# A change to a kernel

A Trainium2 kernel in Tile for eight cores. Each change is traced through the code before it is run; then its result is given, and at the end why.

## The inputs

From the reference program:

~~~python
kernel_name = 'mk_adaln_ffn_d1_seqx_r8_6dcb56'
~~~

The reference program's inputs, by name, type and shape, before any split over the cores:

~~~text
x: bfloat16 [16, 128, 256]
cond_2048: bfloat16 [16, 256]
L0_cond_ada_w: bfloat16 [256, 1536]
L0_cond_ada_b: bfloat16 [1536]
L0_cond_qkv_w: bfloat16 [256, 6144]
L0_cond_qkv_b: bfloat16 [6144]
L0_cond_out_w: bfloat16 [2048, 256]
L0_cond_out_b: bfloat16 [256]
L0_cond_ffn_w1: bfloat16 [256, 1024]
L0_cond_ffn_b1: bfloat16 [1024]
L0_cond_ffn_w2: bfloat16 [1024, 256]
L0_cond_ffn_b2: bfloat16 [256]
L0_ffn_router_w: bfloat16 [16, 256]
L0_ffn_w_gate: bfloat16 [16, 256, 176]
L0_ffn_w_up: bfloat16 [16, 256, 176]
L0_ffn_w_down: bfloat16 [16, 176, 256]
L0_ffn_sh_gate: bfloat16 [256, 704]
L0_ffn_sh_up: bfloat16 [256, 704]
L0_ffn_sh_down: bfloat16 [704, 256]
L0_ffn_sh_gate_w: bfloat16 [256, 1]
~~~

## The kernel

This version passes the check below.

~~~python
from concourse import mybir
from concourse.masks import make_identity
F32 = mybir.dt.float32
BF = mybir.dt.bfloat16
ACT = mybir.ActivationFunctionType
ALU = mybir.AluOpType
AX = mybir.AxisListType
B8 = ("core_a", "core_b", "hbm")
def input_shard_spec():
    return {"x": (B8, None, None), "cond_2048": (B8, None)}
def kernel(tc, ins, outs):
    nc = tc.nc
    out = outs[0]
    mult, add, sub = ALU.mult, ALU.add, ALU.subtract
    SC = 128 ** -0.5
    with (
        tc.sbuf_pool(name="cst", bufs=1) as cst,
        tc.sbuf_pool(name="wk", bufs=2) as wk,
        tc.psum_pool(name="ps", bufs=2) as ps,
    ):
        junk = cst.tile([128, 256], BF, name="junk")
        nc.vector.memset(junk[:], 0.25)
        ident = cst.tile([128, 128], BF, name="ident")
        make_identity(nc, ident[:])
        ones = cst.tile([1, 128], BF, name="ones")
        nc.gpsimd.memset(ones[:], 1.0)
        mhalf = cst.tile([128, 2], F32, name="mhalf")
        nc.gpsimd.memset(mhalf[:], -0.5)
        def load(shape, src, name, eng=nc.sync):
            t = cst.tile(shape, BF, name=name)
            eng.dma_start(out=t[:], in_=src)
            return t
        def row(src):
            return src.rearrange("(o f) -> o f", o=1)
        aw = ins["L0_cond_ada_w"].rearrange("(p k) n -> p k n", k=2)
        qw = ins["L0_cond_qkv_w"].rearrange("(p k) n -> p k n", k=2)
        ow = ins["L0_cond_out_w"].rearrange("(h p) f -> p h f", p=128)
        qkvw = [[None] * 3 for _ in range(4)]
        def load_qkv(g, j):
            c = j * 2048 + g * 512
            qkvw[g][j] = load([128, 2, 512], qw[:, :, c:c + 512], f"qkvw{g}_{j}")
        x_sb = load([128, 2, 256], ins["x"].rearrange("b t f -> t b f"), "x_sb")
        rowsC2 = load([2, 256], ins["cond_2048"][:, :], "rowsC2", nc.scalar)
        rowsA = load([6, 256], ins["L0_cond_ada_b"].rearrange("(c f) -> c f", f=256), "rowsA", nc.scalar)
        rowsB = load([48, 128], ins["L0_cond_qkv_b"].rearrange("(c f) -> c f", f=128), "rowsB", nc.gpsimd)
        rowsF = load([8, 128], ins["L0_cond_ffn_b1"].rearrange("(c f) -> c f", f=128), "rowsF", nc.gpsimd)
        rowO = load([1, 256], row(ins["L0_cond_out_b"]), "rowO", nc.gpsimd)
        rowF2 = load([1, 256], row(ins["L0_cond_ffn_b2"]), "rowF2", nc.gpsimd)
        abv = ins["L0_cond_ada_b"].rearrange("(o a g f) -> o a g f", o=1, a=2, g=3)
        rowsE = load([1, 2, 256], abv[:, :, 2, :], "rowsE", nc.gpsimd)
        rowsR = load([16, 256], ins["L0_ffn_router_w"][:, :], "rowsR", nc.gpsimd)
        rowG = load([1, 256], ins["L0_ffn_sh_gate_w"].rearrange("f o -> o f"), "rowG", nc.gpsimd)
        adaw1 = load([128, 2, 512], aw[:, :, 0:512], "adaw1")
        for g in range(2):
            for j in range(3):
                load_qkv(g, j)
        outw = [load([128, 4, 256], ow[:, 0:4, :], "outw0")]
        load_qkv(2, 0)
        load_qkv(2, 1)
        outw.append(load([128, 4, 256], ow[:, 4:8, :], "outw1"))
        load_qkv(2, 2)
        load_qkv(3, 0)
        load_qkv(3, 1)
        adaw2 = load([128, 2, 1024], aw[:, :, 512:1536], "adaw2")
        load_qkv(3, 2)
        outw.append(load([128, 4, 256], ow[:, 8:12, :], "outw2"))
        outw.append(load([128, 4, 256], ow[:, 12:16, :], "outw3"))
        w1 = load([128, 2, 1024], ins["L0_cond_ffn_w1"].rearrange("(p k) n -> p k n", k=2), "w1")
        w2 = load([128, 8, 256], ins["L0_cond_ffn_w2"].rearrange("(m p) f -> p m f", p=128), "w2")
        shg = load([128, 2, 704], ins["L0_ffn_sh_gate"].rearrange("(p k) n -> p k n", k=2), "shg")
        shu = load([128, 2, 704], ins["L0_ffn_sh_up"].rearrange("(p k) n -> p k n", k=2), "shu")
        shd = load([128, 5, 256], ins["L0_ffn_sh_down"][0:640, :].rearrange("(m p) f -> p m f", p=128), "shd")
        shd2 = load([64, 256], ins["L0_ffn_sh_down"][640:704, :], "shd2")
        wgr = ins["L0_ffn_w_gate"].rearrange("e (p k) i -> p e k i", k=2)
        wur = ins["L0_ffn_w_up"].rearrange("e (p k) i -> p e k i", k=2)
        wg = [load([128, 16, 176], wgr[:, :, k, :], f"wg{k}") for k in range(2)]
        wu = [load([128, 16, 176], wur[:, :, k, :], f"wu{k}") for k in range(2)]
        wd = load([128, 22, 256], ins["L0_ffn_w_down"].rearrange("e (j m) f -> (e j) m f", m=22), "wd")
        def mm(out_, lhsT, rhs, start, stop):
            return nc.tensor.matmul(out_, lhsT=lhsT, rhs=rhs, start=start, stop=stop)
        def warm(n):
            for _ in range(n):
                pw = ps.tile([128, 256], F32, name="pw", tag="mm")
                mm(pw[:], junk[:, 0:128], junk[:], True, True)
        colA = cst.tile([128, 2, 2], BF, name="colA")
        abc = cst.tile([128, 2, 6], F32, name="abc")
        adac = [None] * 6
        def cond_cols():
            pA = ps.tile([128, 2, 2], BF, name="pA", tag="tp")
            for k in range(2):
                nc.tensor.transpose(pA[:, k, :], rowsC2[:, k::2], ident[0:2, 0:2])
            nc.vector.tensor_copy(colA[:], pA[:])
        def bias_cols():
            pA = ps.tile([128, 2, 6], BF, name="pA6", tag="tp")
            for k in range(2):
                nc.tensor.transpose(pA[:, k, :], rowsA[:, k::2], ident[0:6, 0:6])
            nc.vector.tensor_copy(abc[:], pA[:])
        def ada_cols(c, w, base):
            pc = ps.tile([128, 2, 2], F32, name="pc", tag="tp")
            for k in range(2):
                for kk in range(2):
                    mm(pc[:, k, :], w[:, kk, base + k:base + 256:2], colA[:, kk, :], kk == 0, kk == 1)
            t = cst.tile([128, 2, 2], F32, name=f"adac{c}")
            adac[c] = t
            nc.vector.scalar_tensor_tensor(
                out=t[:], in0=pc[:], scalar=1.0 if c in (1, 4) else 0.0,
                in1=abc[:, :, c:c + 1].to_broadcast([128, 2, 2]), op0=add, op1=add)
        def rstd(srcs, name):
            n = len(srcs)
            mv = cst.tile([128, n, 2], F32, name=f"mv{name}")
            rs = cst.tile([128, n], F32, name=f"rs{name}")
            ve = cst.tile([128, n], F32, name=f"ve{name}")
            sts = []
            for i, src in enumerate(srcs):
                st = wk.tile([128, 6], F32, name="st")
                nc.vector.bn_stats(out=st[:], in_=src)
                sts.append(st)
            for i, st in enumerate(sts):
                nc.vector.bn_aggr(out=mv[:, i, :], in_=st[:])
            nc.vector.tensor_scalar(out=ve[:], in0=mv[:, :, 1], scalar1=1e-6, scalar2=None, op0=add)
            nc.gpsimd.tensor_tensor(out=rs[:], in0=ve[:], in1=mhalf[:, 0:n], op=ALU.pow)
            return mv, rs
        def centre(src, mv, rs, i):
            xn = wk.tile([128, 256], BF, name="xn")
            nc.vector.tensor_scalar(out=xn[:], in0=src, scalar1=mv[:, i, 0:1], scalar2=rs[:, i:i + 1], op0=sub,
                                    op1=mult)
            return xn
        def turn(xn, dst, cs, csc, b):
            pt = ps.tile([128, 2, 128], BF, name="ptx", tag="tp")
            for k in range(2):
                nc.tensor.transpose(pt[:, k, :], xn[:, k::2], ident[:])
            nc.vector.tensor_scalar(
                out=dst[:, 0, b, :], in0=pt[:, 0, :], scalar1=adac[csc][:, 0, b:b + 1],
                scalar2=adac[cs][:, 0, b:b + 1], op0=mult, op1=add)
            nc.scalar.activation(dst[:, 1, b, :], pt[:, 1, :], ACT.Identity, bias=adac[cs][:, 1, b:b + 1],
                                 scale=adac[csc][:, 1, b:b + 1])
        x1T = cst.tile([128, 2, 2, 128], BF, name="x1T")
        colB = cst.tile([128, 56], F32, name="colB")
        sq = cst.tile([128, 16], F32, name="sq")
        def qkv_bias():
            pB = ps.tile([128, 56], BF, name="pB", tag="tp")
            nc.tensor.transpose(pB[:, 0:48], rowsB[:], ident[0:48, 0:48])
            nc.tensor.transpose(pB[:, 48:56], rowsF[:], ident[0:8, 0:8])
            nc.vector.tensor_scalar(out=sq[:], in0=pB[:, 0:16], scalar1=SC, scalar2=None, op0=mult)
            nc.vector.tensor_copy(colB[:], pB[:])
        acc = []
        def start_acc():
            for b in range(2):
                a = ps.tile([128, 256], F32, name=f"acc{b}", tag=f"acc{b}", bufs=1)
                mm(a[:], ones[:], rowO[:], True, False)
                acc.append(a)
        qT = [wk.tile([128, 4, 2, 128], BF, name="qT", bufs=4) for _ in range(4)]
        kT = [wk.tile([128, 4, 2, 128], BF, name="kT", bufs=4) for _ in range(4)]
        V = [[wk.tile([128, 512], BF, name="V", bufs=8) for _ in range(2)] for _ in range(4)]
        def qk(g, which, h2):
            w = qkvw[g][0 if which == "q" else 1]
            dst = (qT if which == "q" else kT)[g]
            pq = ps.tile([128, 2, 256], F32, name="pq", tag="mm")
            for i in range(2):
                for k in range(2):
                    c = (h2 + i) * 128
                    mm(pq[:, i, :], w[:, k, c:c + 128], x1T[:, k, :, :], k == 0, k == 1)
            if which == "q":
                for i in range(2):
                    h = g * 4 + h2 + i
                    nc.scalar.activation(dst[:, h2 + i, :, :].rearrange("p b t -> p (b t)"), pq[:, i, :],
                                         ACT.Identity, bias=sq[:, h:h + 1], scale=SC)
            else:
                h0 = 16 + g * 4 + h2
                nc.vector.tensor_tensor(
                    out=dst[:, h2:h2 + 2, :, :].rearrange("p h b t -> p h (b t)"), in0=pq[:],
                    in1=colB[:, h0:h0 + 2].unsqueeze(2).to_broadcast([128, 2, 256]), op=add)
        def evac(dst, src, on_act):
            if on_act:
                nc.scalar.copy(dst, src)
            else:
                nc.vector.tensor_copy(dst, src)
        def val(g, b, on_act=True):
            pv = ps.tile([128, 512], F32, name="pv", tag="mm")
            for k in range(2):
                mm(pv[:], x1T[:, k, b, :], qkvw[g][2][:, k, :], k == 0, k == 1)
            evac(V[g][b][:], pv[:], on_act)
        gates = cst.tile([128, 2, 2, 256], F32, name="gates")
        rwT = cst.tile([128, 2, 17], BF, name="rwT")
        class Unit:
            def __init__(self, g, b):
                self.g, self.b = g, b
            def S(self):
                self.s = ps.tile([128, 4, 128], F32, name="S", tag="s")
                for i in range(4):
                    mm(self.s[:, i, :], qT[self.g][:, i, self.b, :], kT[self.g][:, i, self.b, :], True, True)
                self.nm = wk.tile([128, 4], F32, name="nm", bufs=3)
                nc.vector.tensor_reduce(out=self.nm[:], in_=self.s[:], axis=AX.X, op=ALU.max, negate=True)
                self.p = wk.tile([128, 4, 128], BF, name="P", bufs=3)
                self.zs = wk.tile([128, 4], F32, name="zs", bufs=3)
            def X(self, i0, i1):
                for i in range(i0, i1):
                    nc.scalar.activation(self.p[:, i, :], self.s[:, i, :], ACT.Exp, bias=self.nm[:, i:i + 1],
                                         scale=1.0, accum_out=self.zs[:, i:i + 1])
            def N(self, on_dve=False):
                rz = wk.tile([128, 4], F32, name="rz", bufs=3)
                nc.vector.reciprocal(rz[:], self.zs[:])
                self.pn = wk.tile([128, 4, 128], BF, name="Pn", bufs=3)
                if on_dve:
                    for i in range(4):
                        nc.vector.tensor_scalar(out=self.pn[:, i, :], in0=self.p[:, i, :], scalar1=rz[:, i:i + 1],
                                                scalar2=None, op0=mult)
                else:
                    nc.gpsimd.tensor_tensor(out=self.pn[:], in0=self.p[:],
                                            in1=rz[:].unsqueeze(2).to_broadcast([128, 4, 128]), op=mult)
            def F(self):
                pt = ps.tile([128, 4, 128], BF, name="pt", tag="tp")
                for i in range(4):
                    nc.tensor.transpose(pt[:, i, :], self.pn[:, i, :], ident[:])
                self.pT = wk.tile([128, 4, 128], BF, name="PT", bufs=3)
                nc.vector.tensor_copy(self.pT[:], pt[:])
            def V(self):
                po = ps.tile([128, 4, 128], F32, name="po", tag="tp")
                for i in range(4):
                    mm(po[:, i, :], V[self.g][self.b][:, i * 128:(i + 1) * 128], self.pT[:, i, :], True, True)
                self.oT = wk.tile([128, 4, 128], BF, name="OT", bufs=3)
                nc.vector.tensor_tensor(
                    out=self.oT[:], in0=po[:],
                    in1=colB[:, 32 + self.g * 4:36 + self.g * 4].unsqueeze(2).to_broadcast([128, 4, 128]), op=add)
            def P(self):
                for i in range(4):
                    mm(acc[self.b][:], self.oT[:, i, :], outw[self.g][:, i, :], False, self.g == 3 and i == 3)
        def gate(gi):
            c = (0, 768)[gi]
            pg = ps.tile([128, 2, 256], F32, name="pg", tag="mm")
            for b in range(2):
                for kk in range(2):
                    mm(pg[:, b, :], colA[:, kk, b:b + 1].to_broadcast([128, 128]), adaw2[:, kk, c:c + 256],
                       kk == 0, False)
                mm(pg[:, b, :], ones[:], rowsE[:, gi, :], False, True)
            evac(gates[:, gi, :, :], pg[:], gi == 0)
        sel = cst.tile([16, 16, 8], BF, name="sel")
        def router_cols():
            nc.gpsimd.tensor_copy(sel[:], ident[0:16, 0:16].unsqueeze(2).to_broadcast([16, 16, 8]))
            pC = ps.tile([128, 2, 18], BF, name="pC", tag="tp")
            for k in range(2):
                nc.tensor.transpose(pC[:, k, 0:16], rowsR[:, k::2], ident[0:16, 0:16])
                nc.tensor.transpose(pC[:, k, 16:17], rowG[:, k::2], ident[0:1, 0:1])
            nc.vector.tensor_copy(rwT[:], pC[:, :, 0:17])
        x2T = cst.tile([128, 2, 2, 128], BF, name="x2T")
        hT = cst.tile([128, 2, 2, 128], BF, name="hT")
        xr = [cst.tile([128, 256], F32, name=f"xr{b}") for b in range(2)]
        xn2, h1T, acc2, hb = [None] * 2, [None] * 2, [None] * 2, [None] * 2
        Cb, sg, cT = [None] * 2, [None] * 2, [None] * 2
        sacc, f1 = [None] * 2, [None] * 2
        stat2 = [None] * 2
        def residual(b):
            t1 = wk.tile([128, 256], F32, name="t1")
            nc.vector.tensor_tensor(out=t1[:], in0=acc[b][:], in1=gates[:, 0, b, :], op=mult)
            nc.vector.tensor_tensor(out=xr[b][:], in0=t1[:], in1=x_sb[:, b, :], op=add)
            stat2[b] = rstd([xr[b][:]], f"2{b}")
        def centre2(b):
            xn2[b] = centre(xr[b][:], stat2[b][0], stat2[b][1], 0)
        def ffn1(b, mh):
            if mh == 0:
                h1T[b] = wk.tile([128, 8, 128], BF, name="h1T")
                acc2[b] = ps.tile([128, 256], F32, name="acc2", tag=f"acc{b}", bufs=1)
                mm(acc2[b][:], ones[:], rowF2[:], True, False)
            pf = ps.tile([128, 4, 128], F32, name="pf", tag="mm")
            for i in range(4):
                m = mh * 4 + i
                for k in range(2):
                    mm(pf[:, i, :], w1[:, k, m * 128:(m + 1) * 128], x2T[:, k, b, :], k == 0, k == 1)
            for i in range(4):
                m = mh * 4 + i
                nc.scalar.activation(h1T[b][:, m, :], pf[:, i, :], ACT.Gelu, bias=colB[:, 48 + m:49 + m])
        def ffn2(b, m0, m1):
            for m in range(m0, m1):
                mm(acc2[b][:], h1T[b][:, m, :], w2[:, m, :], False, m == 7)
        def hidden(b):
            t2 = wk.tile([128, 256], F32, name="t2")
            nc.vector.tensor_tensor(out=t2[:], in0=acc2[b][:], in1=gates[:, 1, b, :], op=mult)
            hb[b] = wk.tile([128, 256], BF, name="hb")
            nc.vector.tensor_tensor(out=hb[b][:], in0=t2[:], in1=xr[b][:], op=add)
        def hidden_T(b):
            ph = ps.tile([128, 2, 128], BF, name="ph", tag="tp")
            for k in range(2):
                nc.tensor.transpose(ph[:, k, :], hb[b][:, k::2], ident[:])
            nc.vector.tensor_copy(hT[:, :, b, :], ph[:])
        def router(b):
            pl = ps.tile([128, 17], F32, name="pl", tag="tp")
            for k in range(2):
                mm(pl[:], hT[:, k, b, :], rwT[:, k, :], k == 0, k == 1)
            lg = wk.tile([128, 17], F32, name="lg")
            nc.vector.tensor_copy(lg[:], pl[:])
            m8 = wk.tile([128, 8], F32, name="m8")
            nc.vector.max(out=m8[:], in_=lg[:, 0:16])
            nmx = wk.tile([128, 1], F32, name="nmx")
            nc.vector.tensor_scalar(out=nmx[:], in0=m8[:, 0:1], scalar1=-0.5, scalar2=None, op0=mult)
            th = wk.tile([128, 16], F32, name="th")
            nc.scalar.activation(th[:], lg[:, 0:16], ACT.Tanh, bias=nmx[:], scale=0.5)
            ts = wk.tile([128, 1], F32, name="ts")
            nc.scalar.activation(ts[:], lg[:, 16:17], ACT.Tanh, scale=0.5)
            nc.vector.memset(m8[:, 4:8], 3.0e38)
            rep = wk.tile([128, 16], F32, name="rep")
            nc.vector.match_replace(out=rep[:], in_to_replace=m8[:], in_values=lg[:, 0:16], imm_value=-3.0e38)
            mask = wk.tile([128, 16], F32, name="mask")
            nc.vector.tensor_tensor(out=mask[:], in0=rep[:], in1=lg[:, 0:16], op=ALU.not_equal)
            dn = wk.tile([128, 16], F32, name="dn")
            nc.vector.tensor_scalar(out=dn[:], in0=th[:], scalar1=-1.0, scalar2=1.0, op0=mult, op1=add)
            nc.vector.reciprocal(dn[:], dn[:])
            ex = wk.tile([128, 16], F32, name="ex")
            Z = wk.tile([128, 1], F32, name="Z")
            nc.vector.scalar_tensor_tensor(out=ex[:], in0=th[:], scalar=1.0, in1=dn[:], op0=add, op1=mult,
                                           accum_out=Z[:])
            em = wk.tile([128, 16], F32, name="em")
            s4 = wk.tile([128, 1], F32, name="s4")
            nc.vector.scalar_tensor_tensor(out=em[:], in0=ex[:], scalar=1.0, in1=mask[:], op0=mult, op1=mult,
                                           accum_out=s4[:])
            den = wk.tile([128, 1], F32, name="den")
            nc.vector.scalar_tensor_tensor(out=den[:], in0=Z[:], scalar=1e-9, in1=s4[:], op0=mult, op1=ALU.max)
            rden = wk.tile([128, 1], F32, name="rden")
            nc.vector.reciprocal(rden[:], den[:])
            cmb = wk.tile([128, 16], BF, name="cmb")
            nc.vector.tensor_scalar(out=cmb[:], in0=em[:], scalar1=rden[:], scalar2=None, op0=mult)
            cT[b] = cmb
            sg[b] = cst.tile([128, 1], F32, name=f"sg{b}")
            half = 0.5 if b else 0.25
            nc.vector.tensor_scalar(out=sg[b][:], in0=ts[:], scalar1=half, scalar2=half, op0=mult, op1=add)
        def spread(b):
            pct = ps.tile([16, 128], BF, name="pct", tag="tp")
            nc.tensor.transpose(pct[:], cT[b][:], ident[:])
            ct = wk.tile([16, 128], BF, name="cT")
            nc.vector.tensor_copy(ct[:], pct[:])
            pcb = ps.tile([128, 128], F32, name="pcb", tag="tp")
            mm(pcb[:], sel[:].rearrange("a b c -> a (b c)"), ct[:], True, True)
            Cb[b] = cst.tile([128, 128], BF, name=f"Cb{b}")
            nc.vector.tensor_copy(Cb[b][:], pcb[:])
        def glu(b, tiles, gate_w, up_w, rows, by_tanh=False):
            n = len(tiles)
            pg = ps.tile([128, 4, 128], F32, name="pgg", tag="mm")
            pu = ps.tile([128, 4, 128], F32, name="puu", tag="s")
            for dst, w in ((pg, gate_w), (pu, up_w)):
                for i, t in enumerate(tiles):
                    for k in range(2):
                        mm(dst[0:rows, i, :], w(k, t), hT[:, k, b, :], k == 0, k == 1)
            act = wk.tile([128, 4, 128], BF, name="act", bufs=4)
            if by_tanh:
                tg = wk.tile([128, 4, 128], F32, name="tg")
                tw = wk.tile([128, 4, 128], F32, name="tw")
                nc.scalar.activation(tg[0:rows, 0:n, :], pg[0:rows, 0:n, :], ACT.Tanh, scale=0.5)
                nc.vector.scalar_tensor_tensor(out=tw[0:rows, 0:n, :], in0=tg[0:rows, 0:n, :], scalar=1.0,
                                               in1=pg[0:rows, 0:n, :], op0=add, op1=mult)
                nc.vector.tensor_tensor(out=act[0:rows, 0:n, :], in0=pu[0:rows, 0:n, :], in1=tw[0:rows, 0:n, :],
                                        op=mult)
            else:
                sl = wk.tile([128, 4, 128], BF, name="sl")
                nc.scalar.activation(sl[0:rows, 0:n, :], pg[0:rows, 0:n, :], ACT.Silu)
                nc.vector.tensor_tensor(out=act[0:rows, 0:n, :], in0=pu[0:rows, 0:n, :], in1=sl[0:rows, 0:n, :],
                                        op=mult)
            return act
        SH = (((0, 1, 2), 128), ((3, 4), 128), ((5,), 64))
        sha = [[None] * 3 for _ in range(2)]
        def shared_up(b, j):
            tiles, rows = SH[j]
            gw = lambda k, t: shg[:, k, t * 128:min(704, (t + 1) * 128)]
            uw = lambda k, t: shu[:, k, t * 128:min(704, (t + 1) * 128)]
            sha[b][j] = glu(b, tiles, gw, uw, rows, by_tanh=(b == 0))
        def shared_down(b, j):
            tiles, rows = SH[j]
            if j == 0:
                sacc[b] = ps.tile([128, 256], F32, name="sacc", tag=f"acc{b}", bufs=1)
            for i, t in enumerate(tiles):
                mm(sacc[b][:], sha[b][j][0:rows, i, :], shd[:, t, :] if t < 5 else shd2[:], t == 0, t == 5)
        def finish_shared(b):
            f1[b] = cst.tile([128, 256], F32, name=f"f1{b}")
            nc.vector.scalar_tensor_tensor(out=f1[b][:], in0=sacc[b][:], scalar=sg[b][:], in1=x_sb[:, b, :],
                                           op0=mult, op1=add)
        def routed(b):
            racc = ps.tile([128, 256], F32, name="racc", tag=f"acc{b}", bufs=1)
            def w(t_):
                return lambda k, t: t_[k].rearrange("p e (j m) -> p (e j) m", m=22)[:, :, t]
            for i0 in range(0, 22, 4):
                tiles = tuple(range(i0, min(22, i0 + 4)))
                n = len(tiles)
                a = glu(b, tiles, w(wg), w(wu), 128)
                a2 = wk.tile([128, 4, 128], BF, name="a2", bufs=4)
                nc.vector.tensor_tensor(out=a2[:, 0:n, :], in0=a[:, 0:n, :],
                                        in1=Cb[b][:].unsqueeze(1).to_broadcast([128, n, 128]), op=mult)
                for i, t in enumerate(tiles):
                    mm(racc[:], a2[:, i, :], wd[:, t, :], t == 0, t == 21)
            mine = cst.tile([128, 256], BF, name=f"mine{b}")
            nc.vector.tensor_tensor(out=mine[:], in0=racc[:], in1=f1[b][:], op=add)
            return mine
        every = [cst.tile([128, 8, 256], BF, name=f"every{b}") for b in range(2)]
        def send(b, mine):
            with tc.collective(replica_groups=[list(range(8))], shared_outs=[every[b][:]], sems=1) as cc:
                (recv,) = cc.sems
                cc.remote_dma_broadcast_einops(every[b][:], mine[:], remote_sem=recv, repeat="R p f -> S p R f")
                cc.wait_inc(recv, 16, acquire=[every[b][:]])
            nc.sync.dma_start(out=out.rearrange("(r b) t f -> b t r f", b=2)[b], in_=every[b][:])
        U = [Unit(g, b) for g, b in ((0, 0), (0, 1), (1, 0), (2, 0), (1, 1), (3, 0), (2, 1), (3, 1))]
        ET = mybir.EngineType
        with tc.manual_schedule(engines={ET.PE, ET.Activation, ET.DVE, ET.Pool}):
            dummy = cst.tile([1, 2], F32, name="dummy")
            nc.scalar.activation(dummy[:], junk[0:1, 0:2], ACT.Exp)
            warm(13)
            mv, rs = rstd([x_sb[:, b, :] for b in range(2)], "1")
            cond_cols()
            warm(4)
            xn = [centre(x_sb[:, b, :], mv, rs, b) for b in range(2)]
            bias_cols()
            warm(1)
            ada_cols(1, adaw1, 256)
            ada_cols(0, adaw1, 0)
            warm(2)
            for b in range(2):
                turn(xn[b], x1T, 0, 1, b)
                warm(1)
            qkv_bias()
            qk(0, "q", 0), qk(0, "k", 0), qk(0, "q", 2), qk(0, "k", 2)
            val(0, 0, False), U[0].S()
            start_acc()
            def nop():
                pass
            def slot(s, qa=nop, ka=nop, qb=nop, kb=nop, vv=nop, mid=nop):
                U[s].X(0, 2)
                qa()
                if s < 7:
                    U[s + 1].S()
                ka()
                U[s].X(2, 4)
                if s >= 2:
                    U[s - 2].P()
                qb()
                mid()
                U[s].N(s == 7)
                if s >= 1:
                    U[s - 1].F()
                kb()
                if s >= 1:
                    U[s - 1].V()
                vv()
            def qki(g, w, h2):
                return lambda: qk(g, w, h2)
            def vi(g, b, on_act=True):
                return lambda: val(g, b, on_act)
            slot(0, qki(1, "q", 0), qki(1, "k", 0), qki(1, "q", 2), qki(1, "k", 2))
            slot(1, qki(2, "q", 0), qki(2, "k", 0), qki(2, "q", 2), qki(2, "k", 2), vi(0, 1))
            slot(2, qki(3, "q", 0), qki(3, "k", 0), kb=vi(1, 0))
            slot(3, qki(3, "q", 2), qki(3, "k", 2), kb=vi(2, 0))
            slot(4, ka=vi(1, 1, False), qb=vi(3, 0), kb=lambda: gate(0))
            slot(5, ka=vi(2, 1), kb=lambda: (ada_cols(3, adaw2, 256), ada_cols(4, adaw2, 512)))
            slot(6, ka=vi(3, 1), kb=router_cols)
            slot(7, mid=lambda: residual(0), kb=lambda: gate(1))
            centre2(0)
            U[6].P(), turn(xn2[0], x2T, 3, 4, 0), U[7].F(), ffn1(0, 0), U[7].V(), ffn1(0, 1), U[7].P()
            residual(1), ffn2(0, 0, 8), hidden(0), hidden_T(0), centre2(1)
            shared_up(0, 0), router(0), shared_up(0, 1), turn(xn2[1], x2T, 3, 4, 1)
            ffn1(1, 0), ffn1(1, 1), shared_down(0, 0), shared_up(0, 2), spread(0), shared_down(0, 1)
            ffn2(1, 0, 8), shared_down(0, 2), hidden(1), finish_shared(0), hidden_T(1)
        m = routed(0)
        send(0, m)
        router(1), spread(1)
        for j in range(3):
            shared_up(1, j), shared_down(1, j)
        finish_shared(1)
        m = routed(1)
        send(1, m)
~~~

## The check

Each version is built for the chip and then run in the instruction-level simulator with its race detector on. The run must end, and the outputs must be finite and agree with the reference within bounds. A version can fail by a data race, a semaphore race, a deadlock, NaN or inf, wrong values, a read of memory that it has not written, or a refusal by the build. The simulator fills memory that was never written with NaN and refuses most reads of bytes that still belong to an earlier tile. Tile gives a tile its slot at its first write; tiles of one tag take their slots in the order in which the code first writes them, while other ready work may be reordered; a deadlock over slots is found when the kernel is built.

## Change 1, to the kernel above

~~~diff
--- before.py
+++ after.py
@@ -43,28 +43,19 @@
         rowsC2 = load([2, 256], ins["cond_2048"][:, :], "rowsC2", nc.scalar)
         rowsA = load([6, 256], ins["L0_cond_ada_b"].rearrange("(c f) -> c f", f=256), "rowsA", nc.scalar)
         rowsB = load([48, 128], ins["L0_cond_qkv_b"].rearrange("(c f) -> c f", f=128), "rowsB", nc.gpsimd)
-        rowsF = load([8, 128], ins["L0_cond_ffn_b1"].rearrange("(c f) -> c f", f=128), "rowsF", nc.gpsimd)
-        rowO = load([1, 256], row(ins["L0_cond_out_b"]), "rowO", nc.gpsimd)
-        rowF2 = load([1, 256], row(ins["L0_cond_ffn_b2"]), "rowF2", nc.gpsimd)
-        abv = ins["L0_cond_ada_b"].rearrange("(o a g f) -> o a g f", o=1, a=2, g=3)
-        rowsE = load([1, 2, 256], abv[:, :, 2, :], "rowsE", nc.gpsimd)
-        rowsR = load([16, 256], ins["L0_ffn_router_w"][:, :], "rowsR", nc.gpsimd)
-        rowG = load([1, 256], ins["L0_ffn_sh_gate_w"].rearrange("f o -> o f"), "rowG", nc.gpsimd)
         adaw1 = load([128, 2, 512], aw[:, :, 0:512], "adaw1")
-        for g in range(2):
-            for j in range(3):
-                load_qkv(g, j)
-        outw = [load([128, 4, 256], ow[:, 0:4, :], "outw0")]
-        load_qkv(2, 0)
-        load_qkv(2, 1)
-        outw.append(load([128, 4, 256], ow[:, 4:8, :], "outw1"))
+        outw = [None] * 4
+        def load_out(g):
+            outw[g] = load([128, 4, 256], ow[:, g * 4:g * 4 + 4, :], f"outw{g}")
+        for g, j in ((0, 0), (0, 1), (1, 0), (1, 1), (0, 2), (2, 0), (2, 1), (3, 0), (3, 1), (1, 2)):
+            load_qkv(g, j)
+        load_out(0)
         load_qkv(2, 2)
-        load_qkv(3, 0)
-        load_qkv(3, 1)
+        load_out(1)
+        load_qkv(3, 2)
+        load_out(2)
+        load_out(3)
         adaw2 = load([128, 2, 1024], aw[:, :, 512:1536], "adaw2")
-        load_qkv(3, 2)
-        outw.append(load([128, 4, 256], ow[:, 8:12, :], "outw2"))
-        outw.append(load([128, 4, 256], ow[:, 12:16, :], "outw3"))
         w1 = load([128, 2, 1024], ins["L0_cond_ffn_w1"].rearrange("(p k) n -> p k n", k=2), "w1")
         w2 = load([128, 8, 256], ins["L0_cond_ffn_w2"].rearrange("(m p) f -> p m f", p=128), "w2")
         shg = load([128, 2, 704], ins["L0_ffn_sh_gate"].rearrange("(p k) n -> p k n", k=2), "shg")
@@ -105,11 +96,21 @@
             nc.vector.scalar_tensor_tensor(
                 out=t[:], in0=pc[:], scalar=1.0 if c in (1, 4) else 0.0,
                 in1=abc[:, :, c:c + 1].to_broadcast([128, 2, 2]), op0=add, op1=add)
+        small = {}
+        def small_loads():
+            for name, shape, src in (
+                ("O", [1, 256], row(ins["L0_cond_out_b"])),
+                ("E", [1, 256], row(ins["L0_cond_ada_b"][512:768])),
+                ("F1", [1, 1024], row(ins["L0_cond_ffn_b1"])),
+                ("F2", [1, 256], row(ins["L0_cond_ffn_b2"])),
+                ("R", [16, 256], ins["L0_ffn_router_w"][:, :]),
+                ("G", [1, 256], ins["L0_ffn_sh_gate_w"].rearrange("f o -> o f")),
+            ):
+                small[name] = load(shape, src, f"row{name}", nc.gpsimd)
         def rstd(srcs, name):
             n = len(srcs)
             mv = cst.tile([128, n, 2], F32, name=f"mv{name}")
             rs = cst.tile([128, n], F32, name=f"rs{name}")
-            ve = cst.tile([128, n], F32, name=f"ve{name}")
             sts = []
             for i, src in enumerate(srcs):
                 st = wk.tile([128, 6], F32, name="st")
@@ -117,6 +118,7 @@
                 sts.append(st)
             for i, st in enumerate(sts):
                 nc.vector.bn_aggr(out=mv[:, i, :], in_=st[:])
+            ve = cst.tile([128, n], F32, name=f"ve{name}")
             nc.vector.tensor_scalar(out=ve[:], in0=mv[:, :, 1], scalar1=1e-6, scalar2=None, op0=add)
             nc.gpsimd.tensor_tensor(out=rs[:], in0=ve[:], in1=mhalf[:, 0:n], op=ALU.pow)
             return mv, rs
@@ -126,28 +128,26 @@
                                     op1=mult)
             return xn
         def turn(xn, dst, cs, csc, b):
-            pt = ps.tile([128, 2, 128], BF, name="ptx", tag="tp")
-            for k in range(2):
-                nc.tensor.transpose(pt[:, k, :], xn[:, k::2], ident[:])
-            nc.vector.tensor_scalar(
-                out=dst[:, 0, b, :], in0=pt[:, 0, :], scalar1=adac[csc][:, 0, b:b + 1],
-                scalar2=adac[cs][:, 0, b:b + 1], op0=mult, op1=add)
-            nc.scalar.activation(dst[:, 1, b, :], pt[:, 1, :], ACT.Identity, bias=adac[cs][:, 1, b:b + 1],
+            pt = [ps.tile([128, 128], BF, name=f"ptx{k}", tag=("tp", "s")[k]) for k in range(2)]
+            for k in range(2):
+                nc.tensor.transpose(pt[k][:], xn[:, k::2], ident[:])
+            nc.vector.tensor_scalar(out=dst[:, 0, b, :], in0=pt[0][:], scalar1=adac[csc][:, 0, b:b + 1],
+                                    scalar2=adac[cs][:, 0, b:b + 1], op0=mult, op1=add)
+            nc.scalar.activation(dst[:, 1, b, :], pt[1][:], ACT.Identity, bias=adac[cs][:, 1, b:b + 1],
                                  scale=adac[csc][:, 1, b:b + 1])
         x1T = cst.tile([128, 2, 2, 128], BF, name="x1T")
-        colB = cst.tile([128, 56], F32, name="colB")
+        colB = cst.tile([128, 48], F32, name="colB")
         sq = cst.tile([128, 16], F32, name="sq")
         def qkv_bias():
-            pB = ps.tile([128, 56], BF, name="pB", tag="tp")
-            nc.tensor.transpose(pB[:, 0:48], rowsB[:], ident[0:48, 0:48])
-            nc.tensor.transpose(pB[:, 48:56], rowsF[:], ident[0:8, 0:8])
+            pB = ps.tile([128, 48], BF, name="pB", tag="tp")
+            nc.tensor.transpose(pB[:], rowsB[:], ident[0:48, 0:48])
             nc.vector.tensor_scalar(out=sq[:], in0=pB[:, 0:16], scalar1=SC, scalar2=None, op0=mult)
             nc.vector.tensor_copy(colB[:], pB[:])
         acc = []
         def start_acc():
             for b in range(2):
                 a = ps.tile([128, 256], F32, name=f"acc{b}", tag=f"acc{b}", bufs=1)
-                mm(a[:], ones[:], rowO[:], True, False)
+                mm(a[:], ones[:], small["O"][:], True, False)
                 acc.append(a)
         qT = [wk.tile([128, 4, 2, 128], BF, name="qT", bufs=4) for _ in range(4)]
         kT = [wk.tile([128, 4, 2, 128], BF, name="kT", bufs=4) for _ in range(4)]
@@ -180,7 +180,7 @@
             for k in range(2):
                 mm(pv[:], x1T[:, k, b, :], qkvw[g][2][:, k, :], k == 0, k == 1)
             evac(V[g][b][:], pv[:], on_act)
-        gates = cst.tile([128, 2, 2, 256], F32, name="gates")
+        gates = cst.tile([128, 2, 256], F32, name="gates")
         rwT = cst.tile([128, 2, 17], BF, name="rwT")
         class Unit:
             def __init__(self, g, b):
@@ -225,63 +225,65 @@
             def P(self):
                 for i in range(4):
                     mm(acc[self.b][:], self.oT[:, i, :], outw[self.g][:, i, :], False, self.g == 3 and i == 3)
-        def gate(gi):
-            c = (0, 768)[gi]
+        def gate():
             pg = ps.tile([128, 2, 256], F32, name="pg", tag="mm")
             for b in range(2):
                 for kk in range(2):
-                    mm(pg[:, b, :], colA[:, kk, b:b + 1].to_broadcast([128, 128]), adaw2[:, kk, c:c + 256],
-                       kk == 0, False)
-                mm(pg[:, b, :], ones[:], rowsE[:, gi, :], False, True)
-            evac(gates[:, gi, :, :], pg[:], gi == 0)
+                    mm(pg[:, b, :], colA[:, kk, b:b + 1].to_broadcast([128, 128]), adaw2[:, kk, 0:256], kk == 0, False)
+                mm(pg[:, b, :], ones[:], small["E"][:], False, True)
+            evac(gates[:], pg[:], True)
         sel = cst.tile([16, 16, 8], BF, name="sel")
         def router_cols():
             nc.gpsimd.tensor_copy(sel[:], ident[0:16, 0:16].unsqueeze(2).to_broadcast([16, 16, 8]))
             pC = ps.tile([128, 2, 18], BF, name="pC", tag="tp")
             for k in range(2):
-                nc.tensor.transpose(pC[:, k, 0:16], rowsR[:, k::2], ident[0:16, 0:16])
-                nc.tensor.transpose(pC[:, k, 16:17], rowG[:, k::2], ident[0:1, 0:1])
+                nc.tensor.transpose(pC[:, k, 0:16], small["R"][:, k::2], ident[0:16, 0:16])
+                nc.tensor.transpose(pC[:, k, 16:17], small["G"][:, k::2], ident[0:1, 0:1])
             nc.vector.tensor_copy(rwT[:], pC[:, :, 0:17])
         x2T = cst.tile([128, 2, 2, 128], BF, name="x2T")
         hT = cst.tile([128, 2, 2, 128], BF, name="hT")
-        xr = [cst.tile([128, 256], F32, name=f"xr{b}") for b in range(2)]
-        xn2, h1T, acc2, hb = [None] * 2, [None] * 2, [None] * 2, [None] * 2
+        xr = [cst.tile([128, 256], BF, name=f"xr{b}") for b in range(2)]
+        xn2, h1T, acc2, pf = [None] * 2, [None] * 2, [None] * 2, [[None] * 2 for _ in range(2)]
         Cb, sg, cT = [None] * 2, [None] * 2, [None] * 2
         sacc, f1 = [None] * 2, [None] * 2
         stat2 = [None] * 2
         def residual(b):
             t1 = wk.tile([128, 256], F32, name="t1")
-            nc.vector.tensor_tensor(out=t1[:], in0=acc[b][:], in1=gates[:, 0, b, :], op=mult)
+            nc.vector.tensor_tensor(out=t1[:], in0=acc[b][:], in1=gates[:, b, :], op=mult)
             nc.vector.tensor_tensor(out=xr[b][:], in0=t1[:], in1=x_sb[:, b, :], op=add)
             stat2[b] = rstd([xr[b][:]], f"2{b}")
         def centre2(b):
             xn2[b] = centre(xr[b][:], stat2[b][0], stat2[b][1], 0)
+        xrT = cst.tile([128, 2, 2, 128], BF, name="xrT")
+        def residual_T(b):
+            px = ps.tile([128, 2, 128], BF, name="px", tag="tp")
+            for k in range(2):
+                nc.tensor.transpose(px[:, k, :], xr[b][:, k::2], ident[:])
+            nc.vector.tensor_copy(xrT[:, :, b, :], px[:])
+        def ffn_bias(b):
+            h1T[b] = wk.tile([128, 8, 128], BF, name="h1T")
+            acc2[b] = ps.tile([128, 2, 128], F32, name="acc2", tag=f"acc{b}", bufs=1)
+            for mh in range(2):
+                pf[b][mh] = ps.tile([128, 4, 128], F32, name="pf", tag="mm")
+                for i in range(4):
+                    m = mh * 4 + i
+                    mm(pf[b][mh][:, i, :], small["F1"][:, m * 128:(m + 1) * 128], ones[:], True, False)
         def ffn1(b, mh):
-            if mh == 0:
-                h1T[b] = wk.tile([128, 8, 128], BF, name="h1T")
-                acc2[b] = ps.tile([128, 256], F32, name="acc2", tag=f"acc{b}", bufs=1)
-                mm(acc2[b][:], ones[:], rowF2[:], True, False)
-            pf = ps.tile([128, 4, 128], F32, name="pf", tag="mm")
+            p = pf[b][mh]
             for i in range(4):
                 m = mh * 4 + i
                 for k in range(2):
-                    mm(pf[:, i, :], w1[:, k, m * 128:(m + 1) * 128], x2T[:, k, b, :], k == 0, k == 1)
-            for i in range(4):
-                m = mh * 4 + i
-                nc.scalar.activation(h1T[b][:, m, :], pf[:, i, :], ACT.Gelu, bias=colB[:, 48 + m:49 + m])
-        def ffn2(b, m0, m1):
-            for m in range(m0, m1):
-                mm(acc2[b][:], h1T[b][:, m, :], w2[:, m, :], False, m == 7)
+                    mm(p[:, i, :], w1[:, k, m * 128:(m + 1) * 128], x2T[:, k, b, :], False, k == 1)
+            nc.scalar.activation(h1T[b][:, mh * 4:mh * 4 + 4, :], p[:], ACT.Gelu)
+        def ffn2(b):
+            for k in range(2):
+                mm(acc2[b][:, k, :], small["F2"][:, k::2], ones[:], True, False)
+                for m in range(8):
+                    mm(acc2[b][:, k, :], w2[:, m, k::2], h1T[b][:, m, :], False, m == 7)
         def hidden(b):
-            t2 = wk.tile([128, 256], F32, name="t2")
-            nc.vector.tensor_tensor(out=t2[:], in0=acc2[b][:], in1=gates[:, 1, b, :], op=mult)
-            hb[b] = wk.tile([128, 256], BF, name="hb")
-            nc.vector.tensor_tensor(out=hb[b][:], in0=t2[:], in1=xr[b][:], op=add)
-        def hidden_T(b):
-            ph = ps.tile([128, 2, 128], BF, name="ph", tag="tp")
-            for k in range(2):
-                nc.tensor.transpose(ph[:, k, :], hb[b][:, k::2], ident[:])
-            nc.vector.tensor_copy(hT[:, :, b, :], ph[:])
+            for k in range(2):
+                nc.vector.scalar_tensor_tensor(out=hT[:, k, b, :], in0=acc2[b][:, k, :], scalar=adac[5][:, k, b:b + 1],
+                                               in1=xrT[:, k, b, :], op0=mult, op1=add)
         def router(b):
             pl = ps.tile([128, 17], F32, name="pl", tag="tp")
             for k in range(2):
@@ -394,7 +396,7 @@
                 cc.remote_dma_broadcast_einops(every[b][:], mine[:], remote_sem=recv, repeat="R p f -> S p R f")
                 cc.wait_inc(recv, 16, acquire=[every[b][:]])
             nc.sync.dma_start(out=out.rearrange("(r b) t f -> b t r f", b=2)[b], in_=every[b][:])
-        U = [Unit(g, b) for g, b in ((0, 0), (0, 1), (1, 0), (2, 0), (1, 1), (3, 0), (2, 1), (3, 1))]
+        U = [Unit(g, b) for g, b in ((0, 0), (0, 1), (1, 0), (2, 0), (3, 0), (1, 1), (2, 1), (3, 1))]
         ET = mybir.EngineType
         with tc.manual_schedule(engines={ET.PE, ET.Activation, ET.DVE, ET.Pool}):
             dummy = cst.tile([1, 2], F32, name="dummy")
@@ -405,6 +407,7 @@
             warm(4)
             xn = [centre(x_sb[:, b, :], mv, rs, b) for b in range(2)]
             bias_cols()
+            small_loads()
             warm(1)
             ada_cols(1, adaw1, 256)
             ada_cols(0, adaw1, 0)
@@ -414,46 +417,56 @@
                 warm(1)
             qkv_bias()
             qk(0, "q", 0), qk(0, "k", 0), qk(0, "q", 2), qk(0, "k", 2)
-            val(0, 0, False), U[0].S()
-            start_acc()
+            U[0].S()
             def nop():
                 pass
-            def slot(s, qa=nop, ka=nop, qb=nop, kb=nop, vv=nop, mid=nop):
+            def full(s, qa, ka, qb, kb, vv):
                 U[s].X(0, 2)
                 qa()
-                if s < 7:
-                    U[s + 1].S()
+                U[s + 1].S()
                 ka()
                 U[s].X(2, 4)
                 if s >= 2:
                     U[s - 2].P()
                 qb()
-                mid()
-                U[s].N(s == 7)
+                U[s].N()
                 if s >= 1:
                     U[s - 1].F()
                 kb()
                 if s >= 1:
                     U[s - 1].V()
                 vv()
+            def lean(s, va=nop, vb=nop, mid=nop):
+                U[s].X(0, 4)
+                if s < 7:
+                    U[s + 1].S()
+                va()
+                if s >= 4:
+                    U[s - 2].V()
+                vb()
+                U[s - 1].F()
+                U[s - 2].P()
+                mid()
+                U[s].N(s == 7)
             def qki(g, w, h2):
                 return lambda: qk(g, w, h2)
             def vi(g, b, on_act=True):
                 return lambda: val(g, b, on_act)
-            slot(0, qki(1, "q", 0), qki(1, "k", 0), qki(1, "q", 2), qki(1, "k", 2))
-            slot(1, qki(2, "q", 0), qki(2, "k", 0), qki(2, "q", 2), qki(2, "k", 2), vi(0, 1))
-            slot(2, qki(3, "q", 0), qki(3, "k", 0), kb=vi(1, 0))
-            slot(3, qki(3, "q", 2), qki(3, "k", 2), kb=vi(2, 0))
-            slot(4, ka=vi(1, 1, False), qb=vi(3, 0), kb=lambda: gate(0))
-            slot(5, ka=vi(2, 1), kb=lambda: (ada_cols(3, adaw2, 256), ada_cols(4, adaw2, 512)))
-            slot(6, ka=vi(3, 1), kb=router_cols)
-            slot(7, mid=lambda: residual(0), kb=lambda: gate(1))
-            centre2(0)
-            U[6].P(), turn(xn2[0], x2T, 3, 4, 0), U[7].F(), ffn1(0, 0), U[7].V(), ffn1(0, 1), U[7].P()
-            residual(1), ffn2(0, 0, 8), hidden(0), hidden_T(0), centre2(1)
-            shared_up(0, 0), router(0), shared_up(0, 1), turn(xn2[1], x2T, 3, 4, 1)
-            ffn1(1, 0), ffn1(1, 1), shared_down(0, 0), shared_up(0, 2), spread(0), shared_down(0, 1)
-            ffn2(1, 0, 8), shared_down(0, 2), hidden(1), finish_shared(0), hidden_T(1)
+            full(0, qki(1, "q", 0), qki(1, "k", 0), qki(1, "q", 2), qki(1, "k", 2), vi(0, 0, False))
+            start_acc()
+            full(1, qki(2, "q", 0), qki(2, "k", 0), qki(2, "q", 2), qki(2, "k", 2), vi(0, 1))
+            full(2, qki(3, "q", 0), qki(3, "k", 0), qki(3, "q", 2), qki(3, "k", 2), vi(1, 0))
+            lean(3, vi(2, 0, False), vi(3, 0))
+            lean(4, vi(1, 1), gate)
+            lean(5, vi(2, 1), lambda: [ada_cols(c, adaw2, c * 256 - 512) for c in (3, 4, 5)])
+            lean(6, vi(3, 1), router_cols)
+            lean(7, vb=lambda: residual(0))
+            U[6].V(), centre2(0), ffn_bias(0), U[7].F(), U[6].P(), turn(xn2[0], x2T, 3, 4, 0), residual_T(0)
+            ffn1(0, 0), U[7].V(), ffn1(0, 1), U[7].P()
+            residual(1), ffn2(0), hidden(0), centre2(1), ffn_bias(1)
+            shared_up(0, 0), router(0), turn(xn2[1], x2T, 3, 4, 1), residual_T(1)
+            ffn1(1, 0), ffn1(1, 1), shared_up(0, 1), shared_down(0, 0), shared_up(0, 2), spread(0), shared_down(0, 1)
+            ffn2(1), hidden(1), shared_down(0, 2), finish_shared(0)
         m = routed(0)
         send(0, m)
         router(1), spread(1)
~~~

### Trace

1. Hunks, in order.
- Loads: `rowsF`, `rowO`, `rowF2`, `rowsE`, `rowsR`, `rowG` leave the top; `load_out(g)` fills `outw[g]`; the DMA order changes.
- `small_loads` issues six gpsimd loads: O, E, F1 `[1, 1024]`, F2, R, G.
- `rstd`: `ve` is declared later.
- `turn`: one `tp` tile becomes two, tags `tp` and `s`.
- `colB` shrinks from 56 to 48 columns; `rowsF` goes.
- `gates` shrinks to `[128, 2, 256]`; `gate()` keeps only the first gate.
- `xr` becomes BF; `xrT` and `residual_T` are new (`tp`).
- `ffn_bias` opens two `pf` tiles (`mm`) early, and `acc2` becomes `[128, 2, 128]`; `ffn1` adds with start False; `ffn2` yields a transposed result; `hidden` writes `hT` directly.
- `U` order: (3,0) moves ahead of (1,1). `slot` splits into `full` and `lean`; the final section is reordered.

2. Loads. Are all twelve qkv pieces still loaded? The loop gives (0,0), (0,1), (1,0), (1,1), (0,2), (2,0), (2,1), (3,0), (3,1), (1,2), which is ten; then (2,2) and (3,2). All twelve, and `load_out` covers 0..3. The `small` entries are written by `small_loads()` after `bias_cols()`. Their first reader is `start_acc()`, after `full(0)`. Present under the right keys.

3. Indices. `ada_cols(c, adaw2, c * 256 - 512)` gives bases 256, 512 and 768; 768 + 256 = 1024, the width of `adaw2`. `adac[5]` is written in `lean(5)`, ahead of `hidden(0)`. The E slice 512:768 is ada chunk 2, the old g = 2, a = 0. `colB` is read up to 32 + 16 = 48. These are in range.

4. PSUM space: `mm` 2, `tp` 2, `s` 2, `acc0` 1, `acc1` 1 make eight banks, unchanged. `turn` borrows an `s` slot. In the opening section U[0].S comes afterwards; at the turn for b = 0 U[7].X(0, 4) has already been issued, so U[7].s will be freed by ACT. No cycle there.

5. Attention order. Does each `U[s].V` find its values? U[0].V is in `full(1)`, after `val(0,0)` in `full(0)`. U[1] = (0,1) has V in `full(2)`, after `val(0,1)` in `full(1)`. U[2] = (1,0) has V in `lean(4)`, `val(1,0)` in `full(2)`. U[3] = (2,0) and U[4] = (3,0) use values from `lean(3)`. U[5], U[6] and U[7] use `lean(4)`, `lean(5)` and `lean(6)`. U[4].S in `lean(3)` needs the group 3 q and k, made in `full(2)`. `lean(3)` runs U[1].P, whose `oT` came from `full(2)`. All are written first.

6. Is acc[0] complete at `residual(0)`? The b = 0 units are 0, 2, 3, 4; U[4].P, with stop at g == 3, runs in `lean(6)`. `residual(0)` is `vb` of `lean(7)`. Complete. U[7].P precedes `residual(1)`.

7. `ffn_bias(0)` and the `mm` tag. pf[0][0] and pf[0][1] take both slots. Up to `ffn1(0, 1)` the code writes U[7].F (`tp`), the P of U[6] (acc1), `turn` (`tp`, `s`), `residual_T` (`tp`) and U[7].V (`tp`). None asks for `mm`, so both slots are freed by the two Gelu instructions.

8. `ffn_bias(1)` and the `mm` tag. It writes pf[1][0] and pf[1][1], again both slots, once the b = 0 tiles are released. The code that follows is `shared_up(0, 0), router(0), turn(xn2[1], ...), residual_T(1)`, then `ffn1(1, 0), ffn1(1, 1)`. `shared_up(0, 0)` calls `glu`, whose first tile is `pg = ps.tile(..., name="pgg", tag="mm")`, a third live tile of a two-slot tag (`ps` has `bufs=2`, no override). Its first write is the first matmul of `glu`, as `dst` starts with `pg`. A slot comes free only when pf[1][0] has its last reader, `nc.scalar.activation(h1T[b]..., p[:], ACT.Gelu)` in `ffn1(1, 0)`.

9. Can `ffn1(1, 0)` run ahead of that matmul? Its matmuls are on PE, and the section stands under `tc.manual_schedule(engines={ET.PE, ET.Activation, ET.DVE, ET.Pool})`. The body of that call is not printed; its name and the hand-interleaved code indicate that the listed engines keep code order. In that order the pgg matmul precedes `ffn1(1, 0)` on PE. So pgg waits for pf[1][0] to be released, the release waits for the Gelu, the Gelu waits for PE matmuls queued behind pgg. The old code created `pf` inside `ffn1` and drained it at once, so it never held `mm` across another `mm` request. This is a cycle over slots, seen when slots are assigned.

10. Written-bits in `pf`. `ffn_bias` issues four matmuls with start True to columns 0–127, 128–255, 256–383 and 384–511 of one bank, all 128 partitions. The Trainium skill's PSUM page states that a first matmul clears the bits of the whole 2 KiB bank over the quadrants written. After i = 3 only columns 384–511 have bits set. In `ffn1`, k == 0 with start False overwrites for i = 0, 1, 2, dropping the b1 bias of those blocks, and adds only for i = 3. Six of eight blocks per b lose their bias: finite but wrong, as far as the biases are not negligible; their size is not printed. It needs the run to be reached.

11. `ffn2` opens k = 0, finishes its eight adds, then opens k = 1; the second clear hits a finished group, whose data stays. `gate` likewise finishes b = 0 first. These hold.

12. `hidden` reads `acc2` from PSUM and `xrT` from SBUF: one PSUM tensor input, and `adac[5]` is a [128, 1] scalar. Legal. The tag `acc0` goes acc, acc2, sacc, racc, with `hidden(0)` before `shared_down(0, 0)`. Also sound.

13. Ranking. The slot cycle of steps 8 and 9 is met while the kernel is built, on every schedule that keeps PE's code order. The lost bias of step 10 would come only in a run. Should the scheduler be free to lift `ffn1(1, 0)`, wrong values would remain. The forecast is a deadlock over the `mm` slots, between `ffn_bias(1)` and `shared_up(0, 0)`.

Verdict before the run: it deadlocks (chance of passing: 3 in 100).

### Result

The version deadlocked.

~~~text
concourse.bass_interp.DeadlockException: Deadlock detected!
Tile pgg_881 (needed by I-883, InstMatmult from kernel.py::71) is waiting for a slot of tag 'mm' of pool 'ps' (bufs=2); all of that tag's slots are held by pf_871, pf_876.
If the tiles on a line above must be live at the same time, raise bufs= for their tag or give some of them another tag.
Core 0, ins I-884, InstMatmult from kernel.py::71 deadlocked waiting for instruction I-883, InstMatmult from kernel.py::71 to start in instruction I-884
Core 0, ins I-885, InstMatmult from kernel.py::71 deadlocked waiting for instruction I-884, InstMatmult from kernel.py::71 to start in instruction I-885
~~~

## Trying a fix

Steps 8 and 9 hold: `pgg_881`, at I-883, lacks an `mm` slot because `pf_871` and `pf_876` come from `ffn_bias(1)`. Opening them after `shared_up(0, 0)` cures it. Step 10's clears also lose bias; here one matmul with start True is to cover each `pf` bank.

~~~diff
--- before.py
+++ after.py
@@ -102,5 +102,5 @@
                 ("O", [1, 256], row(ins["L0_cond_out_b"])),
                 ("E", [1, 256], row(ins["L0_cond_ada_b"][512:768])),
-                ("F1", [1, 1024], row(ins["L0_cond_ffn_b1"])),
+                ("F1", [8, 128], ins["L0_cond_ffn_b1"].rearrange("(c f) -> c f", f=128)),
                 ("F2", [1, 256], row(ins["L0_cond_ffn_b2"])),
                 ("R", [16, 256], ins["L0_ffn_router_w"][:, :]),
@@ -266,7 +266,6 @@
             for mh in range(2):
                 pf[b][mh] = ps.tile([128, 4, 128], F32, name="pf", tag="mm")
-                for i in range(4):
-                    m = mh * 4 + i
-                    mm(pf[b][mh][:, i, :], small["F1"][:, m * 128:(m + 1) * 128], ones[:], True, False)
+                mm(pf[b][mh][:], small["F1"][:],
+                   ident[0:8, mh * 4:mh * 4 + 4].unsqueeze(2).to_broadcast([8, 4, 128]), True, False)
         def ffn1(b, mh):
             p = pf[b][mh]
@@ -464,6 +463,6 @@
             U[6].V(), centre2(0), ffn_bias(0), U[7].F(), U[6].P(), turn(xn2[0], x2T, 3, 4, 0), residual_T(0)
             ffn1(0, 0), U[7].V(), ffn1(0, 1), U[7].P()
-            residual(1), ffn2(0), hidden(0), centre2(1), ffn_bias(1)
-            shared_up(0, 0), router(0), turn(xn2[1], x2T, 3, 4, 1), residual_T(1)
+            residual(1), ffn2(0), hidden(0), centre2(1)
+            shared_up(0, 0), router(0), ffn_bias(1), turn(xn2[1], x2T, 3, 4, 1), residual_T(1)
             ffn1(1, 0), ffn1(1, 1), shared_up(0, 1), shared_down(0, 0), shared_up(0, 2), spread(0), shared_down(0, 1)
             ffn2(1), hidden(1), shared_down(0, 2), finish_shared(0)
~~~

After `shared_up(0, 0)`, only `pgg` can delay the second `pf`, and its readers are already queued; no `mm` tile is requested before `ffn1(1, 1)`. The 8-row bias times a broadcast slice of `ident` fills all 512 columns, so every later add finds its bits set. The bank count is unchanged. The new risks are the three-dimensional broadcast as moving operand and the rounding of `xr` to BF; both look modest. Chance of passing: 86 in 100.

The patched version stopped with an error in the simulator.

~~~text
concourse.bass_interp.WorkerFailure: Worker process crashed during simulation: 1 (exit code 1), 2 (exit code 1), 3 (exit code 1), 4 (exit code 1), 5 (exit code 1), 6 (exit code 1), 7 (exit code 1), 8 (exit code 1)
Worker 1 raised RuntimeError: I-803: start=False matmul into pf_776 outside an open accumulation group in that PSUM bank (none started, already stopped, or the data belongs to another group): missing start=True?
(The other workers' errors are in this exception's `raised`, and on stderr.)
~~~

### A second try, on top of the first

The slot deadlock is gone, and the build ends; the first patch fell short in its stop flags. In `ffn_bias` one matmul with start True now opens one group over the whole bank of `pf_776`. `ffn1` still passes `k == 1` as stop, which had suited the four groups before change 1, one for each `i`, each started and stopped in turn. If tiles and instructions share one count, as `pf_871`, `pf_876`, `pgg_881` and I-883 suggest, I-801 and I-802 are the two adds for i = 0, and I-803 is i = 1, k = 0. I-802 stops the group, so I-803, with start False, finds none open. The repair has to stop once, at the eighth add, i = 3, k = 1. The same line serves all four `pf` tiles. `gate` and `ffn2` start and stop each group in turn.

~~~diff
--- before.py
+++ after.py
@@ -273,5 +273,5 @@
                 m = mh * 4 + i
                 for k in range(2):
-                    mm(p[:, i, :], w1[:, k, m * 128:(m + 1) * 128], x2T[:, k, b, :], False, k == 1)
+                    mm(p[:, i, :], w1[:, k, m * 128:(m + 1) * 128], x2T[:, k, b, :], False, i == 3 and k == 1)
             nc.scalar.activation(h1T[b][:, mh * 4:mh * 4 + 4, :], p[:], ACT.Gelu)
         def ffn2(b):
~~~

Eight adds now follow one start in each `pf` bank, and only the eighth stops the group, before the Gelu reads it. On the count above, two adds into a quarter of the bank were accepted, so a partial output is no obstacle. Slots and bank totals do not change. What remains is a later fault not yet reached, in the transposed `ffn2` and `hidden` or in the rounding of `xr` to BF. Chance of passing: 90 in 100.

The patched version passed the check.

The patched version passes in the simulator and was not run on a chip. It cures both faults: each `mm` request can be met, and one start covers each `pf` bank. It gives up opening the second `pf` pair ahead of `shared_up(0, 0)` and `router(0)`; the b = 0 pair still opens early. The move, the single bias matmul and the late stop passed together, so the bias loss was never seen in a run. No further place shows the slip. The rounding of `xr` to BF, which the first try lists among its new risks, came with change 1 and not with the patch.

## Why change 1 failed

Tile's rule, together with PE's code order under `tc.manual_schedule`, decides the deadlock: a tile holds its tag's slot from its first write to its last use, and tiles of one tag are first written in code order. Before the change `ffn1` made `pf` and drained it in the same call, so no other `mm` request fell between.

The lost bias follows from the written-bits: a start clears them over the whole bank, on the quadrants written, so blocks there that are to be continued later must not each begin with a start of their own.

The error of the second run has a rule of its own: for matmuls called as `mm` calls them here, the simulator refuses a start=False matmul outside an open accumulation group in its bank. One start opens one group, so the stop belongs on that group's last add, here the eighth. Before the change each block's start and stop stood side by side. On a chip the Trainium skill's PSUM page gives the stop flag no observable effect, so that error marks a wrong group boundary rather than values seen to be wrong there. The second patch, taken alone, thus only satisfies the simulator's check; the move and the single bias matmul of the first patch are what cure the faults that would matter on a chip.

The first deadlock stops the build, so that version never reaches a chip.

The trace in hindsight. The forecast was right, and step 8 decided it. Step 9 rested on a guess, since the body of `tc.manual_schedule` is not printed; the deadlock bears it out here, as `ffn1(1, 0)` did not run ahead to free a slot.

Step 10's loss of bias follows from the Trainium skill's rule on clearing a bank, but no run showed it: the deadlock came first, and the patched version opens each bank with one start. The size of the biases stays open. Steps 10 and 13 also expect wrong values from a run, but the run might have been refused first; no run decides this.

For `pf` the trace weighed the start flags and not the stop flags. The run that met them is that of the first patch, which joined four groups into one and left a stop on each block.

To carry over. When a change opens PSUM tiles early and drains them in a later call, list every first write of the same tag between the two and compare the live tiles with `bufs`. When several column blocks of one bank are opened before any is continued, check which written-bits the last opening matmul leaves set. When several groups are joined under one start, leave one stop, on the last add.
